# A change to a kernel

A Trainium2 kernel in Tile. Each change is traced through the code before it is run; then its result is given, and at the end why.

## The reference

~~~python
import numpy as np
import jax
import jax.numpy as jnp
def _softmax(x, axis=-1):
    return jax.nn.softmax(x, axis=axis)
def _gelu(x):
    return jax.nn.gelu(x, approximate=True)
def _silu(x):
    return jax.nn.silu(x)
def _sigmoid(x):
    return jax.nn.sigmoid(x)
def _layernorm(x, axis=-1, eps=1e-05):
    m = jnp.mean(x, axis=axis, keepdims=True)
    v = jnp.var(x, axis=axis, keepdims=True)
    return (x - m) / jnp.sqrt(v + eps)
def _scatter_add(tgt, idx, src, axis=0):
    return tgt.at[idx].add(src)
def _segment_sum(src, seg, n):
    return jax.ops.segment_sum(src, seg, n)
kernel_name = 'mk_hybrid_d1_jaxref_r4_d09ad8'
def setup_inputs(seed: int=0):
    np.random.seed(seed)
    _w = jnp.asarray
    def _L0_attn_a_setup():
        import jax, jax.numpy as jnp
        import numpy as np
        HEADS = 32
        key = jax.random.key(seed)
        ks = jax.random.split(key, 5)
        H = 1024
        B, S = (2, 512)
        w_scale = 1.0 / np.sqrt(H)
        return {'x': jax.random.normal(ks[0], (B, S, H), dtype=jnp.float32), 'attn_qkvw': jax.random.normal(ks[1], (H, 3 * H), dtype=jnp.float32) * w_scale, 'attn_qkvb': jax.random.normal(ks[2], (3 * H,), dtype=jnp.float32) * 0.02, 'attn_ow': jax.random.normal(ks[3], (H, H), dtype=jnp.float32) * w_scale, 'attn_ob': jax.random.normal(ks[4], (H,), dtype=jnp.float32) * 0.02}
    _L0_attn_a_in = _L0_attn_a_setup()
    def _L0_attn_b_setup():
        import jax, jax.numpy as jnp
        import numpy as np
        HDC_DIM = 1024
        N_HEADS = 4
        HEAD_DIM = HDC_DIM // N_HEADS
        def _ste_sign(w):
            alpha = jnp.mean(jnp.abs(w), axis=-1, keepdims=True)
            hard = alpha * jnp.sign(w)
            hard = jnp.where(hard == 0, alpha, hard)
            return jax.lax.stop_gradient(hard - w) + w
        key = jax.random.key(seed)
        kx, kq, kk, kv = jax.random.split(key, 4)
        B, T = (4, 512)
        x = jax.random.normal(kx, (B, T, HDC_DIM), dtype=jnp.float32)
        bv_q = jax.random.normal(kq, (N_HEADS, HEAD_DIM), dtype=jnp.float32) * 0.02
        bv_k = jax.random.normal(kk, (N_HEADS, HEAD_DIM), dtype=jnp.float32) * 0.02
        bv_v = jax.random.normal(kv, (N_HEADS, HEAD_DIM), dtype=jnp.float32) * 0.02
        return {'x': x, 'bv_q': bv_q, 'bv_k': bv_k, 'bv_v': bv_v}
    _L0_attn_b_in = _L0_attn_b_setup()
    def _L0_ffn_setup():
        import jax, jax.numpy as jnp
        import numpy as np
        IN_F = 1024
        OUT_F = 1024
        N_CLUSTERS = 64
        THRESHOLD = 0.01
        TEMPERATURE = 0.1
        BATCH, SEQ = (4, 512)
        key = jax.random.key(seed)
        k1, k2, k3, k4, k5 = jax.random.split(key, 5)
        s = 1.0 / np.sqrt(IN_F)
        return {'input': jax.random.normal(k1, (BATCH, SEQ, IN_F), dtype=jnp.float32), 'weight': jax.random.normal(k2, (OUT_F, IN_F), dtype=jnp.float32) * s, 'bias': jax.random.uniform(k3, (OUT_F,), dtype=jnp.float32, minval=-s, maxval=s), 'centroids': jax.random.normal(k4, (N_CLUSTERS, IN_F), dtype=jnp.float32) * s, 'assignments': jax.random.randint(k5, (OUT_F,), 0, N_CLUSTERS, dtype=jnp.int32)}
    _L0_ffn_in = _L0_ffn_setup()
    _d = {'L0_attn_a_x': _L0_attn_a_in['x'], 'L0_attn_a_attn_qkvw': _L0_attn_a_in['attn_qkvw'], 'L0_attn_a_attn_qkvb': _L0_attn_a_in['attn_qkvb'], 'L0_attn_a_attn_ow': _L0_attn_a_in['attn_ow'], 'L0_attn_a_attn_ob': _L0_attn_a_in['attn_ob'], 'L0_attn_b_bv_q': _L0_attn_b_in['bv_q'], 'L0_attn_b_bv_k': _L0_attn_b_in['bv_k'], 'L0_attn_b_bv_v': _L0_attn_b_in['bv_v'], 'L0_ffn_weight': _L0_ffn_in['weight'], 'L0_ffn_bias': _L0_ffn_in['bias'], 'L0_ffn_centroids': _L0_ffn_in['centroids'], 'L0_ffn_assignments': _L0_ffn_in['assignments']}
    _x0 = _d['L0_attn_a_x']
    _d['L0_attn_a_x'] = jax.random.normal(jax.random.fold_in(jax.random.key(seed), 1), (8, 512, 1024), dtype=_x0.dtype)
    del _x0
    return _d
def reference(L0_attn_a_x, L0_attn_a_attn_qkvw, L0_attn_a_attn_qkvb, L0_attn_a_attn_ow, L0_attn_a_attn_ob, L0_attn_b_bv_q, L0_attn_b_bv_k, L0_attn_b_bv_v, L0_ffn_weight, L0_ffn_bias, L0_ffn_centroids, L0_ffn_assignments):
    def _L0_attn_a_ref(x, attn_qkvw, attn_qkvb, attn_ow, attn_ob):
        import jax, jax.numpy as jnp
        import numpy as np
        HEADS = 32
        B, S, H = x.shape
        hd = H // HEADS
        scale = 1.0 / np.sqrt(hd)
        qkv = x @ attn_qkvw + attn_qkvb
        qkv = qkv.reshape(B, S, 3, HEADS, hd)
        q = jnp.transpose(qkv[:, :, 0], (0, 2, 1, 3))
        k = jnp.transpose(qkv[:, :, 1], (0, 2, 1, 3))
        v = jnp.transpose(qkv[:, :, 2], (0, 2, 1, 3))
        scores = jnp.einsum('bhqd,bhkd->bhqk', q, k) * scale
        probs = jax.nn.softmax(scores, axis=-1)
        ctx = jnp.einsum('bhqk,bhkd->bhqd', probs, v)
        ctx = jnp.transpose(ctx, (0, 2, 1, 3)).reshape(B, S, H)
        return ctx @ attn_ow + attn_ob
    def _L0_attn_b_ref(x, bv_q, bv_k, bv_v):
        import jax, jax.numpy as jnp
        import numpy as np
        HDC_DIM = 1024
        N_HEADS = 4
        HEAD_DIM = HDC_DIM // N_HEADS
        def _ste_sign(w):
            alpha = jnp.mean(jnp.abs(w), axis=-1, keepdims=True)
            hard = alpha * jnp.sign(w)
            hard = jnp.where(hard == 0, alpha, hard)
            return jax.lax.stop_gradient(hard - w) + w
        B, T, D = x.shape
        H, HD = (N_HEADS, HEAD_DIM)
        scale = HD ** (-0.5)
        q_bind = _ste_sign(bv_q)
        k_bind = _ste_sign(bv_k)
        v_bind = _ste_sign(bv_v)
        xh = x.reshape(B, T, H, HD)
        Q = xh * q_bind
        K = xh * k_bind
        V = xh * v_bind
        scores = jnp.einsum('bthd,bshd->bhts', Q, K) * scale
        causal = jnp.tril(jnp.ones((T, T), dtype=bool))
        attn = jnp.where(causal, jax.nn.sigmoid(scores * 4.0), 0.0)
        out = jnp.einsum('bhts,bshd->bthd', attn, V)
        return out.reshape(B, T, D)
    def _L0_ffn_ref(input, weight, bias, centroids, assignments):
        import jax, jax.numpy as jnp
        import numpy as np
        IN_F = 1024
        OUT_F = 1024
        N_CLUSTERS = 64
        THRESHOLD = 0.01
        TEMPERATURE = 0.1
        BATCH, SEQ = (4, 512)
        shape = input.shape
        x = input.reshape(-1, shape[-1])
        dots = jax.nn.softmax(x @ centroids.T / TEMPERATURE, axis=-1)
        hits = dots > THRESHOLD
        query_sel = jnp.any(hits, axis=1)
        cluster_sel = jnp.any(hits, axis=0)
        row_sel = cluster_sel[assignments]
        dense = x @ weight.T + bias
        out = jnp.where(query_sel[:, None] & row_sel[None, :], dense, jnp.zeros((), dense.dtype))
        return out.reshape(*shape[:-1], -1)
    x = L0_attn_a_x
    x = x + _L0_attn_a_ref(_layernorm(x, axis=-1), L0_attn_a_attn_qkvw, L0_attn_a_attn_qkvb, L0_attn_a_attn_ow, L0_attn_a_attn_ob)
    x = x + _L0_ffn_ref(_layernorm(x, axis=-1), L0_ffn_weight, L0_ffn_bias, L0_ffn_centroids, L0_ffn_assignments)
    x = x + _L0_attn_b_ref(_layernorm(x, axis=-1), L0_attn_b_bv_q, L0_attn_b_bv_k, L0_attn_b_bv_v)
    x = x + _L0_ffn_ref(_layernorm(x, axis=-1), L0_ffn_weight, L0_ffn_bias, L0_ffn_centroids, L0_ffn_assignments)
    return x
_drawn_inputs = setup_inputs
def setup_inputs(seed=0):
    import zlib
    import numpy as np
    out = dict(_drawn_inputs(seed))
    spreads = {}
    factors = {'L0_attn_b_bv_q': 64.0, 'L0_attn_b_bv_k': 64.0}
    for name, (base, spread) in spreads.items():
        noise = np.random.default_rng([zlib.crc32(name.encode()), seed]).standard_normal(out[name].shape)
        drawn = base * np.exp(spread * noise) if base else spread * noise
        out[name] = jnp.asarray(drawn.astype(out[name].dtype))
    for name, factor in factors.items():
        out[name] = (out[name] * factor).astype(out[name].dtype)
    return out
~~~

## The kernel

This version passes the check below.

~~~python
from contextlib import ExitStack
import numpy as np
import concourse.bass as bass
import concourse.tile as tile
from concourse import mybir
from concourse.bass import ts
from concourse.masks import make_identity
from concourse._compat import with_exitstack
F32 = mybir.dt.float32
I32 = mybir.dt.int32
AF = mybir.ActivationFunctionType
ALU = mybir.AluOpType
AX = mybir.AxisListType
PSUM = bass.MemoryType.PSUM
DRAM = bass.MemoryType.DRAM
P = 128
B, S, H = 8, 512, 1024
NT = B * S
NC = H // P
TPB = S // P
NTILE = NT // P
HEADS_A, HD_A = 32, 32
GH = P // HD_A
SCALE_A = 1.0 / float(np.sqrt(HD_A))
HEADS_B, HD_B = 4, 256
SIG_SCALE = 4.0 * HD_B ** -0.5
NCL = 64
THRESHOLD = 0.01
INV_TEMP = 1.0 / 0.1
EPS = 1e-5
class Consts:
    def __init__(self, nc, pool):
        self.ident = pool.tile([P, P], F32, name="ident")
        make_identity(nc, self.ident)
        self.eps = pool.tile([P, 1], F32, name="eps")
        nc.vector.memset(self.eps, EPS)
        self.ones = pool.tile([P, P], F32, name="ones")
        nc.vector.memset(self.ones, 1.0)
def layernorm(nc, pool, cst, tiles, outs):
    n = len(tiles)
    mv = pool.tile([P, n, 2], F32, tag="ln_mv", name="ln_mv")
    for i, x in enumerate(tiles):
        st = pool.tile([P, 2, 6], F32, tag="ln_st", name="ln_st")
        for j in range(2):
            nc.vector.bn_stats(st[:, j, :], x[:, ts(j, H // 2)])
        nc.vector.bn_aggr(mv[:, i, :], st)
    rstd = pool.tile([P, n], F32, tag="ln_rstd", name="ln_rstd")
    nc.scalar.activation(rstd, mv[:, :, 1], AF.Sqrt, bias=cst.eps)
    nc.vector.reciprocal(rstd, rstd)
    for i, (x, o) in enumerate(zip(tiles, outs)):
        nc.vector.tensor_scalar(o, x, mv[:, i, 0:1], rstd[:, i : i + 1], ALU.subtract, ALU.mult)
def transpose_rows(nc, psum, cst, src, dst):
    for half in range(2):
        tp = psum.tile([P, 4, P], F32, tag="tp", name="tp")
        for j in range(4):
            nc.tensor.transpose(tp[:, j, :], src[:, ts(half * 4 + j, P)], cst.ident)
        if half == 0:
            nc.vector.tensor_copy(dst[:, 0:4, :], tp)
        else:
            nc.scalar.copy(dst[:, 4:8, :], tp)
def softmax_attention(ctx, tc, cst, x, qkvw, qkvb, ow, ob, x1):
    nc = tc.nc
    ctx = ctx.enter_context(ExitStack())
    def sb(name, bufs):
        return ctx.enter_context(tc.tile_pool(name=name, bufs=bufs, reuse_waits="tile"))
    def ps(name, bufs):
        return ctx.enter_context(tc.tile_pool(name=name, bufs=bufs, space=PSUM, reuse_waits="tile"))
    fixed, big, wpool, xpool, small = sb("a_fixed", 1), sb("a_big", 2), sb("a_w", 2), sb("a_x", 3), sb("a_small", 6)
    qk, vp, pp, ptp = sb("a_qk", 2), sb("a_v", 2), sb("a_p", 6), sb("a_pt", 2)
    ps_s, ps_t, ps_m = ps("a_ps_s", 2), ps("a_ps_t", 2), ps("a_ps_m", 2)
    qkvb_s = fixed.tile([P, 3 * NC], F32, name="qkvb_s")
    nc.sync.dma_start(qkvb_s, qkvb)
    ow_s = fixed.tile([P, NC, H], F32, name="ow_s")
    ob_s = fixed.tile([P, H], F32, name="ob_s")
    w_view = qkvw.rearrange("(c p) n -> p c n", p=P)
    def load_norm(b):
        xT = big.tile([P, NC, S], F32, tag="xT", name=f"xT_{b}")
        for i in range(TPB):
            xt = xpool.tile([P, H], F32, tag="x", name=f"x_{b}_{i}")
            nc.sync.dma_start(xt, x[ts(b * TPB + i, P), :])
            layernorm(nc, small, cst, [xt], [xt])
            transpose_rows(nc, ps_t, cst, xt, xT[:, :, ts(i, P)])
        return xT
    def load_weights(g):
        ws = []
        for t in range(3):
            w = wpool.tile([P, NC, P], F32, tag=f"w{t}", name=f"w{t}_{g}")
            nc.sync.dma_start(w, w_view[:, :, ts(t * NC + g, P)])
            ws.append(w)
        return ws
    def project(g, ws, xT):
        outs = []
        for t in range(3):
            acc = ps_m.tile([P, S], F32, tag="mm", name="mm")
            for c in range(NC):
                nc.tensor.matmul(acc, ws[t][:, c, :], xT[:, c, :], start=(c == 0), stop=(c == NC - 1))
            bias = qkvb_s[:, t * NC + g : t * NC + g + 1]
            o = qk.tile([P, S], F32, tag=f"qkv{t}", name=f"qkv{t}")
            if t == 0:
                nc.vector.tensor_scalar(o, acc, bias, SCALE_A, ALU.add, ALU.mult)
            else:
                nc.scalar.activation(o, acc, AF.Identity, bias=bias)
            outs.append(o)
        tp = ps_t.tile([P, TPB, P], F32, tag="tp", name="tp")
        for k in range(TPB):
            nc.tensor.transpose(tp[:, k, :], outs[2][:, ts(k, P)], cst.ident)
        v = vp.tile([P, TPB, P], F32, tag="v", name="v")
        nc.vector.tensor_copy(v, tp)
        return outs[0], outs[1], v
    def attend(qT, kT, v, ctxT_g):
        for qt in range(TPB):
            scs = []
            for hp in range(GH // 2):
                sc = ps_s.tile([P, 2, S], F32, tag="sc", name="sc")
                for j in range(2):
                    rows = ts(hp * 2 + j, HD_A)
                    nc.tensor.matmul(sc[:, j, :], qT[rows, ts(qt, P)], kT[rows, :], start=True, stop=True)
                scs.append(sc)
            pT = ptp.tile([P, GH, TPB, P], F32, tag="pT", name="pT")
            for hp, sc in enumerate(scs):
                nmax = small.tile([P, 2], F32, tag="nmax", name="nmax")
                nc.vector.tensor_reduce(nmax, sc, AX.X, ALU.max, negate=True)
                den = small.tile([P, 2], F32, tag="den", name="den")
                probs = []
                for j in range(2):
                    p = pp.tile([P, S], F32, tag="p", name="p")
                    nc.scalar.activation(
                        p, sc[:, j, :], AF.Exp, bias=nmax[:, j : j + 1], accum_out=den[:, j : j + 1]
                    )
                    probs.append(p)
                nc.vector.reciprocal(den, den)
                for j, p in enumerate(probs):
                    nc.vector.tensor_scalar_mul(p, p, den[:, j : j + 1])
                    tp = ps_t.tile([P, TPB, P], F32, tag="tp", name="tp")
                    for k in range(TPB):
                        nc.tensor.transpose(tp[:, k, :], p[:, ts(k, P)], cst.ident)
                    if j == 0:
                        nc.vector.tensor_copy(pT[:, hp * 2 + j, :, :], tp)
                    else:
                        nc.scalar.copy(pT[:, hp * 2 + j, :, :], tp)
            av = ps_m.tile([P, P], F32, tag="mm", name="av")
            for k in range(TPB):
                for h in range(GH):
                    rows = ts(h, HD_A)
                    nc.tensor.matmul(
                        av[rows, :], v[:, k, rows], pT[:, h, k, :], start=(k == 0), stop=(k == TPB - 1)
                    )
            nc.scalar.copy(ctxT_g[:, ts(qt, P)], av)
    def project_out(b, ctxT):
        for i in range(TPB):
            xt = xpool.tile([P, H], F32, tag="x", name=f"r_{b}_{i}")
            nc.sync.dma_start(xt, x[ts(b * TPB + i, P), :])
            nc.gpsimd.tensor_tensor(xt, xt, ob_s, ALU.add)
            for half in range(2):
                acc = ps_m.tile([P, S], F32, tag="mm", name="mm")
                for c in range(NC):
                    nc.tensor.matmul(
                        acc, ctxT[:, c, ts(i, P)], ow_s[:, c, ts(half, S)], start=(c == 0), stop=(c == NC - 1)
                    )
                nc.vector.tensor_tensor(xt[:, ts(half, S)], acc, xt[:, ts(half, S)], ALU.add)
            nc.gpsimd.dma_start(x1[b][ts(i, P), :], xt)
    for pair in range(B // 2):
        bs = (2 * pair, 2 * pair + 1)
        xTs = [load_norm(b) for b in bs]
        ctxTs = [big.tile([P, NC, S], F32, tag="ctxT", name=f"ctxT_{b}") for b in bs]
        steps = [(g, j) for g in range(NC) for j in range(2)]
        ws, ahead = None, None
        for n in range(len(steps) + 1):
            now = ahead
            if n < len(steps):
                g, j = steps[n]
                if j == 0:
                    ws = load_weights(g)
                ahead = (g, j, project(g, ws, xTs[j]))
            if pair == 0 and n == 0:
                nc.sync.dma_start(ow_s, ow.rearrange("(c p) n -> p c n", p=P))
                nc.sync.dma_start(ob_s, ob.partition_broadcast(P))
            if now is not None:
                g, j, qkv = now
                attend(*qkv, ctxTs[j][:, g, :])
        for j, b in enumerate(bs):
            project_out(b, ctxTs[j])
class Ffn:
    def __init__(self, ctx, tc, cst, wT, bias, cT, assign):
        self.tc, self.cst, self.assign = tc, cst, assign
        nc = tc.nc
        pool = ctx.enter_context(tc.tile_pool(name="f_fixed", bufs=1, reuse_waits="tile"))
        self.cT = pool.tile([P, NC, NCL], F32, name="cT_s")
        nc.sync.dma_start(self.cT, cT.rearrange("(c p) n -> p c n", p=P))
        self.wT = pool.tile([P, NC, H], F32, name="wT_s")
        for c in range(NC):
            nc.sync.dma_start(self.wT[:, c, :], wT[ts(c, P), :])
        self.bias = pool.tile([P, H], F32, name="fb_s")
        nc.sync.dma_start(self.bias, bias.partition_broadcast(P))
        self.row_sel = pool.tile([P, H], F32, name="row_sel")
        self.query_sel = pool.tile([P, NTILE], F32, name="query_sel")
        self.hits = pool.tile([P, NCL], F32, name="hits")
    def run(self, x, dense_tile, dense_done):
        nc, cst = self.tc.nc, self.cst
        with ExitStack() as ctx:
            def sb(name, bufs):
                return ctx.enter_context(self.tc.tile_pool(name=name, bufs=bufs, reuse_waits="tile"))
            def ps(name, bufs):
                return ctx.enter_context(self.tc.tile_pool(name=name, bufs=bufs, space=PSUM, reuse_waits="tile"))
            xpool, tpool, small = sb("f_x", 3), sb("f_xT", 2), sb("f_small", 4)
            ps_t, ps_g, ps_d = ps("f_ps_t", 2), ps("f_ps_g", 2), ps("f_ps_d", 4)
            for t in range(NTILE):
                xt = xpool.tile([P, H], F32, tag="x", name=f"fx_{t}")
                nc.sync.dma_start(xt, x[t // TPB][ts(t % TPB, P), :])
                layernorm(nc, small, cst, [xt], [xt])
                xT = tpool.tile([P, NC, P], F32, tag="xT", name=f"fxT_{t}")
                transpose_rows(nc, ps_t, cst, xt, xT)
                logits = ps_g.tile([P, NCL], F32, tag="g", name="logits")
                for c in range(NC):
                    nc.tensor.matmul(logits, xT[:, c, :], self.cT[:, c, :], start=(c == 0), stop=(c == NC - 1))
                nmax = small.tile([P, 1], F32, tag="nmax", name="nmax")
                nc.vector.tensor_reduce(nmax, logits, AX.X, ALU.max)
                nc.vector.tensor_scalar_mul(nmax, nmax, -INV_TEMP)
                e = small.tile([P, NCL], F32, tag="e", name="e")
                den = small.tile([P, 1], F32, tag="den", name="den")
                nc.scalar.activation(e, logits, AF.Exp, bias=nmax, scale=INV_TEMP, accum_out=den)
                nc.vector.reciprocal(den, den)
                nc.vector.tensor_scalar(e, e, den, THRESHOLD, ALU.mult, ALU.is_gt)
                nc.vector.tensor_reduce(self.query_sel[:, t : t + 1], e, AX.X, ALU.max)
                if t == 0:
                    nc.vector.tensor_copy(self.hits, e)
                else:
                    nc.vector.tensor_max(self.hits, self.hits, e)
                d = dense_tile(t)
                for half in range(2):
                    cols = ts(half, S)
                    acc = ps_d.tile([P, S], F32, tag="d", name="acc")
                    for c in range(NC):
                        nc.tensor.matmul(acc, xT[:, c, :], self.wT[:, c, cols], start=(c == 0), stop=(c == NC - 1))
                    nc.vector.tensor_tensor(d[:, cols], acc, self.bias[:, cols], ALU.add)
                dense_done(t, d)
            self._rows(xpool, small, ps_g, ps_d)
    def _rows(self, pool, small, ps_g, ps_d):
        nc = self.tc.nc
        cluster = small.tile([NCL, 1], I32, tag="iota", name="cluster")
        nc.gpsimd.iota(cluster, pattern=[[0, 1]], base=0, channel_multiplier=1)
        cluster_f = small.tile([NCL, 1], F32, tag="iota_f", name="cluster_f")
        nc.vector.tensor_copy(cluster_f, cluster)
        assign = pool.tile([NCL, H], I32, tag="x", name="assign")
        nc.sync.dma_start(assign, self.assign.partition_broadcast(NCL))
        one_hot = pool.tile([NCL, H], F32, tag="x", name="one_hot")
        nc.vector.tensor_copy(one_hot, assign)
        nc.vector.tensor_scalar(one_hot, one_hot, cluster_f, None, ALU.is_equal)
        count = ps_g.tile([NCL, P], F32, tag="g", name="count")
        nc.tensor.matmul(count, self.hits, self.cst.ones, start=True, stop=True)
        cluster_sel = small.tile([NCL, P], F32, tag="e", name="cluster_sel")
        nc.vector.tensor_scalar(cluster_sel, count, 0.0, None, ALU.is_gt)
        for half in range(2):
            acc = ps_d.tile([P, S], F32, tag="d", name="acc")
            nc.tensor.matmul(acc, cluster_sel, one_hot[:, ts(half, S)], start=True, stop=True)
            nc.vector.tensor_copy(self.row_sel[:, ts(half, S)], acc)
    def gate(self, t, d, x):
        nc = self.tc.nc
        nc.vector.scalar_tensor_tensor(d, d, self.query_sel[:, t : t + 1], self.row_sel, ALU.mult, ALU.mult)
        nc.gpsimd.tensor_tensor(x, x, d, ALU.add)
def ste_sign(nc, pool, w, n, name):
    parts = w.shape[0]
    alpha = pool.tile([parts, n], F32, name=f"alpha_{name}")
    nc.vector.tensor_reduce(alpha, w, AX.X, ALU.add, apply_absolute_value=True)
    nc.vector.tensor_scalar_mul(alpha, alpha, 1.0 / HD_B)
    hard = pool.tile([parts, n, HD_B], F32, name=f"hard_{name}")
    nc.vector.tensor_scalar(hard, w, 0.0, 2.0, ALU.is_ge, ALU.mult)
    for h in range(n):
        nc.vector.tensor_scalar(hard[:, h, :], hard[:, h, :], -1.0, alpha[:, h : h + 1], ALU.add, ALU.mult)
    nc.vector.tensor_tensor(hard, hard, w, ALU.subtract)
    nc.vector.tensor_tensor(hard, hard, w, ALU.add)
    return hard
def bindings(tc, cst, pool, bv_q, bv_k, bv_v):
    nc = tc.nc
    qk_bind = pool.tile([P, NC], F32, name="qk_bind")
    v_bind = pool.tile([P, HEADS_B, HD_B], F32, name="v_bind")
    with ExitStack() as ctx:
        prep = ctx.enter_context(tc.tile_pool(name="prep", bufs=1, reuse_waits="tile"))
        psum = ctx.enter_context(tc.tile_pool(name="prep_ps", bufs=2, space=PSUM, reuse_waits="tile"))
        binds = []
        for name, src in (("q", bv_q), ("k", bv_k)):
            w = prep.tile([HEADS_B, 1, HD_B], F32, name=f"w_{name}")
            nc.sync.dma_start(w[:, 0, :], src)
            binds.append(ste_sign(nc, prep, w, 1, name))
        qkb = prep.tile([HEADS_B, HD_B], F32, name="qkb")
        nc.vector.tensor_tensor(qkb, binds[0][:, 0, :], binds[1][:, 0, :], ALU.mult)
        for j in range(2):
            tp = psum.tile([P, HEADS_B], F32, tag="tp", name="tp")
            nc.tensor.transpose(tp, qkb[:, ts(j, P)], cst.ident[:HEADS_B, :HEADS_B])
            nc.vector.tensor_copy(qk_bind.rearrange("p (h j) -> p h j", j=2)[:, :, j], tp)
        w = prep.tile([P, HEADS_B, HD_B], F32, name="w_v")
        nc.sync.dma_start(w.rearrange("p h d -> p (h d)"), bv_v.rearrange("h d -> (h d)").partition_broadcast(P))
        nc.vector.tensor_copy(v_bind, ste_sign(nc, prep, w, HEADS_B, "v"))
    return qk_bind, v_bind.rearrange("p h d -> p (h d)")
def sigmoid_attention(ctx, tc, cst, ffn, x1, dense, qk_bind, v_bind, x3):
    nc = tc.nc
    ctx = ctx.enter_context(ExitStack())
    def sb(name, bufs):
        return ctx.enter_context(tc.tile_pool(name=name, bufs=bufs, reuse_waits="tile"))
    def ps(name, bufs):
        return ctx.enter_context(tc.tile_pool(name=name, bufs=bufs, space=PSUM, reuse_waits="tile"))
    big, kpool, apool, dpool, lpool, small = (
        sb("c_big", 2), sb("c_k", 1), sb("c_a", 3), sb("c_d", 2), sb("c_l", 2), sb("c_small", 4)
    )
    ps_t, ps_s, ps_o = ps("c_ps_t", 2), ps("c_ps_s", 3), ps("c_ps_o", 2)
    for b in range(B):
        x2 = big.tile([P, TPB, H], F32, tag="x2", name=f"x2_{b}")
        xT = big.tile([P, NC, S], F32, tag="xT", name=f"cxT_{b}")
        v = big.tile([P, TPB, H], F32, tag="v", name=f"cv_{b}")
        for i in range(TPB):
            t = b * TPB + i
            nc.sync.dma_start(x2[:, i, :], x1[b][ts(i, P), :])
            d = dpool.tile([P, H], F32, tag="d", name=f"d_{t}")
            nc.sync.dma_start(d, dense[b][ts(i, P), :])
            ffn.gate(t, d, x2[:, i, :])
            xn = lpool.tile([P, H], F32, tag="xn", name=f"xn_{t}")
            layernorm(nc, small, cst, [x2[:, i, :]], [xn])
            transpose_rows(nc, ps_t, cst, xn, xT[:, :, ts(i, P)])
            nc.gpsimd.tensor_tensor(v[:, i, :], xn, v_bind, ALU.mult)
        kT = kpool.tile([P, NC, S], F32, tag="kT", name=f"kT_{b}")
        for c in range(NC):
            nc.scalar.activation(kT[:, c, :], xT[:, c, :], AF.Copy, scale=qk_bind[:, c : c + 1])
        for hp in range(HEADS_B // 2):
            ats = []
            for h in (2 * hp, 2 * hp + 1):
                at = apool.tile([P, TPB, S], F32, tag="at", name=f"at_{b}_{h}")
                for i in range(TPB):
                    n = S - i * P
                    sc = ps_s.tile([P, S], F32, tag="sc", name="sc")
                    for c in range(2):
                        nc.tensor.matmul(
                            sc[:, :n], kT[:, 2 * h + c, ts(i, P)], xT[:, 2 * h + c, i * P :],
                            start=(c == 0), stop=(c == 1),
                        )
                    nc.scalar.activation(at[:, i, i * P :], sc[:, :n], AF.Sigmoid, scale=SIG_SCALE)
                    nc.gpsimd.affine_select(
                        out=at[:, i, ts(i, P)], in_=at[:, i, ts(i, P)], pattern=[[1, P]],
                        compare_op=ALU.is_ge, fill=0.0, base=0, channel_multiplier=-1,
                    )
                ats.append(at)
            cols = ts(hp, 2 * HD_B)
            for j in range(TPB):
                acc = ps_o.tile([P, 2, HD_B], F32, tag="o", name="acc")
                for k, at in enumerate(ats):
                    for i in range(j + 1):
                        nc.tensor.matmul(
                            acc[:, k, :], at[:, i, ts(j, P)], v[:, i, ts(2 * hp + k, HD_B)],
                            start=(i == 0), stop=(i == j),
                        )
                nc.vector.tensor_tensor(
                    x2[:, j, cols], acc.rearrange("p k d -> p (k d)"), x2[:, j, cols], ALU.add
                )
        for i in range(TPB):
            nc.gpsimd.dma_start(x3[b][ts(i, P), :], x2[:, i, :])
@with_exitstack
def block_kernel(ctx, tc, x, qkvw, qkvb, ow, ob, bv_q, bv_k, bv_v, wT, fbias, cT, assign, out):
    nc = tc.nc
    const = ctx.enter_context(tc.tile_pool(name="const", bufs=1))
    dram = ctx.enter_context(tc.tile_pool(name="dram", bufs=1, space=DRAM))
    cst = Consts(nc, const)
    qk_bind, v_bind = bindings(tc, cst, const, bv_q, bv_k, bv_v)
    x1 = [dram.tile([S, H], F32, name=f"x1_{b}") for b in range(B)]
    dense = [dram.tile([S, H], F32, name=f"dense_{b}") for b in range(B)]
    x3 = [dram.tile([S, H], F32, name=f"x3_{b}") for b in range(B)]
    with ExitStack() as stage:
        softmax_attention(stage, tc, cst, x, qkvw, qkvb, ow, ob, x1)
    ffn = Ffn(ctx, tc, cst, wT, fbias, cT, assign)
    with tc.tile_pool(name="b_dense", bufs=3, reuse_waits="tile") as dpool:
        ffn.run(
            x1,
            lambda t: dpool.tile([P, H], F32, tag="d", name=f"bd_{t}"),
            lambda t, d: nc.gpsimd.dma_start(dense[t // TPB][ts(t % TPB, P), :], d),
        )
    with ExitStack() as stage:
        sigmoid_attention(stage, tc, cst, ffn, x1, dense, qk_bind, v_bind, x3)
    with tc.tile_pool(name="d_dense", bufs=1, reuse_waits="tile") as dpool:
        kept = [dpool.tile([P, H], F32, tag=f"d{t}", name=f"dd_{t}") for t in range(NTILE)]
        ffn.run(x3, lambda t: kept[t], lambda t, d: None)
        with tc.tile_pool(name="d_x", bufs=4, reuse_waits="tile") as xpool:
            for t in range(NTILE):
                xt = xpool.tile([P, H], F32, tag="x", name=f"dx_{t}")
                nc.sync.dma_start(xt, x3[t // TPB][ts(t % TPB, P), :])
                ffn.gate(t, kept[t], xt)
                nc.scalar.dma_start(out[ts(t, P), :], xt)
def kernel(**inputs):
    import concourse.bacc as bacc
    from concourse.bass_utils import run_bass_kernel_spmd
    a = {k: np.asarray(v) for k, v in inputs.items()}
    arrays = {
        "x": a["L0_attn_a_x"].reshape(NT, H),
        "qkvw": a["L0_attn_a_attn_qkvw"],
        "qkvb": a["L0_attn_a_attn_qkvb"].reshape(3 * NC, P).T,
        "ow": a["L0_attn_a_attn_ow"],
        "ob": a["L0_attn_a_attn_ob"],
        "bv_q": a["L0_attn_b_bv_q"],
        "bv_k": a["L0_attn_b_bv_k"],
        "bv_v": a["L0_attn_b_bv_v"],
        "wT": a["L0_ffn_weight"].T,
        "fbias": a["L0_ffn_bias"],
        "cT": a["L0_ffn_centroids"].T,
        "assign": a["L0_ffn_assignments"],
    }
    arrays = {f"in_{k}": np.ascontiguousarray(v) for k, v in arrays.items()}
    nc = bacc.Bacc("TRN2", target_bir_lowering=False, num_devices=1)
    args = [
        nc.dram_tensor(k, v.shape, mybir.dt.from_np(v.dtype), kind="ExternalInput").ap() for k, v in arrays.items()
    ]
    args.append(nc.dram_tensor("out_x", (NT, H), F32, kind="ExternalOutput").ap())
    with tile.TileContext(nc) as tc:
        block_kernel(tc, *args)
    r = run_bass_kernel_spmd(nc, [arrays], core_ids=[0])
    return r.results[0]["out_x"].reshape(B, S, H)
~~~

## The check

Each version is built for the chip and then run in the instruction-level simulator with its race detector on. The run must end, and the outputs must be finite and agree with the reference within bounds. A version can fail by a data race, a semaphore race, a deadlock, NaN or inf, wrong values, a read of memory that it has not written, or a refusal by the build. The simulator fills memory that was never written with NaN and refuses most reads of bytes that still belong to an earlier tile. Tile gives a tile its slot at its first write; tiles of one tag take their slots in the order in which the code first writes them, while other ready work may be reordered; a deadlock over slots is found when the kernel is built. The race detector takes semaphore waits and drains, with what follows from them, as order. Queue order serves between TensorE's matmuls and transposes, except in the row-tile case below; on another engine it does not order a compute instruction's write after an earlier compute instruction's read, whatever the distance. It also counts as data races, when nothing orders them, two engines on one PSUM bank and 32-partition quadrant, reads included; two matmuls from different row tiles of one tiling mode into one bank and quadrant; and two Pool instructions in which different Q7 cores both read or both write the same 16 partitions, the cores being counted from each operand's start partition. A wait on an engine's compute instruction covers its earlier compute instructions. Most reads of SBUF or PSUM bytes last written under another tensor's name are refused, padding included.

## Change 1, to the kernel above

~~~diff
--- before.py
+++ after.py
@@ -1,4 +1,6 @@
+from collections import deque
 from contextlib import ExitStack
+from functools import partial
 import numpy as np
 import concourse.bass as bass
 import concourse.tile as tile
@@ -7,6 +9,7 @@
 from concourse.masks import make_identity
 from concourse._compat import with_exitstack
 F32 = mybir.dt.float32
+BF16 = mybir.dt.bfloat16
 I32 = mybir.dt.int32
 AF = mybir.ActivationFunctionType
 ALU = mybir.AluOpType
@@ -58,128 +61,271 @@
             nc.vector.tensor_copy(dst[:, 0:4, :], tp)
         else:
             nc.scalar.copy(dst[:, 4:8, :], tp)
-def softmax_attention(ctx, tc, cst, x, qkvw, qkvb, ow, ob, x1):
+class Filler:
+    def __init__(self):
+        self.queue, self.done = deque(), set()
+    def add(self, pieces, mark=None):
+        self.queue.extend(pieces)
+        if mark is not None:
+            self.queue.append((0.0, mark))
+    def _run_one(self):
+        weight, what = self.queue.popleft()
+        if callable(what):
+            what()
+        else:
+            self.done.add(what)
+        return weight
+    def total(self):
+        return sum(w for w, _ in self.queue)
+    def take(self, budget):
+        while self.queue and budget > 1e-6:
+            budget -= self._run_one()
+    def until(self, mark):
+        while mark not in self.done:
+            self._run_one()
+def softmax_attention(ctx, tc, cst, x, qkvw, qkvb, vb, ow, ob, x1):
     nc = tc.nc
     ctx = ctx.enter_context(ExitStack())
     def sb(name, bufs):
         return ctx.enter_context(tc.tile_pool(name=name, bufs=bufs, reuse_waits="tile"))
     def ps(name, bufs):
         return ctx.enter_context(tc.tile_pool(name=name, bufs=bufs, space=PSUM, reuse_waits="tile"))
-    fixed, big, wpool, xpool, small = sb("a_fixed", 1), sb("a_big", 2), sb("a_w", 2), sb("a_x", 3), sb("a_small", 6)
-    qk, vp, pp, ptp = sb("a_qk", 2), sb("a_v", 2), sb("a_p", 6), sb("a_pt", 2)
-    ps_s, ps_t, ps_m = ps("a_ps_s", 2), ps("a_ps_t", 2), ps("a_ps_m", 2)
+    fixed, big, wpool, xpool, rpool = sb("a_fixed", 1), sb("a_big", 2), sb("a_w", 2), sb("a_x", 4), sb("a_r", 2)
+    small, qkpool, vpool, ptp, tmp = sb("a_small", 4), sb("a_qk", 3), sb("a_v", 3), sb("a_pt", 2), sb("a_tmp", 2)
+    ps_s, ps_a, ps_m = ps("a_ps_s", 1), ps("a_ps_a", 1), ps("a_ps_m", 2)
     qkvb_s = fixed.tile([P, 3 * NC], F32, name="qkvb_s")
     nc.sync.dma_start(qkvb_s, qkvb)
+    vb_s = fixed.tile([P, H], F32, name="vb_s")
     ow_s = fixed.tile([P, NC, H], F32, name="ow_s")
     ob_s = fixed.tile([P, H], F32, name="ob_s")
+    ident_h = fixed.tile([P, P], BF16, name="ident_h")
+    nc.vector.tensor_copy(ident_h, cst.ident)
+    ones_h = fixed.tile([P, P], BF16, name="ones_h")
+    nc.vector.memset(ones_h, 1.0)
+    parts = [fixed.tile([P, TPB, GH, HD_A], BF16, name=f"parts_{i}") for i in range(2)]
+    for t in parts:
+        nc.vector.memset(t, 0.0)
     w_view = qkvw.rearrange("(c p) n -> p c n", p=P)
-    def load_norm(b):
-        xT = big.tile([P, NC, S], F32, tag="xT", name=f"xT_{b}")
-        for i in range(TPB):
-            xt = xpool.tile([P, H], F32, tag="x", name=f"x_{b}_{i}")
-            nc.sync.dma_start(xt, x[ts(b * TPB + i, P), :])
-            layernorm(nc, small, cst, [xt], [xt])
-            transpose_rows(nc, ps_t, cst, xt, xT[:, :, ts(i, P)])
-        return xT
-    def load_weights(g):
+    xTs, ctxTs, state = {}, {}, {}
+    filler = Filler()
+    def norm_tasks(b):
+        xTs[b] = big.tile([P, NC, S], F32, tag="xT", name=f"xT_{b}")
+        tiles = [xpool.tile([P, H], F32, tag="x", name=f"x_{b}_{i}") for i in range(TPB)]
+        st = {}
+        def load():
+            for i, t in enumerate(tiles):
+                nc.sync.dma_start(t, x[ts(b * TPB + i, P), :])
+        def stats(i):
+            if i == 0:
+                st["mv"] = small.tile([P, TPB, 2], F32, tag="ln_mv", name="ln_mv")
+            part = small.tile([P, 2, 6], F32, tag="ln_st", name="ln_st")
+            for j in range(2):
+                nc.vector.bn_stats(part[:, j, :], tiles[i][:, ts(j, H // 2)])
+            nc.vector.bn_aggr(st["mv"][:, i, :], part)
+        def root():
+            st["rstd"] = small.tile([P, TPB], F32, tag="ln_rstd", name="ln_rstd")
+            nc.scalar.activation(st["rstd"], st["mv"][:, :, 1], AF.Sqrt, bias=cst.eps)
+            nc.vector.reciprocal(st["rstd"], st["rstd"])
+        def scale(i):
+            nc.vector.tensor_scalar(
+                tiles[i], tiles[i], st["mv"][:, i, 0:1], st["rstd"][:, i : i + 1], ALU.subtract, ALU.mult
+            )
+        def half(i, k):
+            def go():
+                tp = ps_m.tile([P, 4, P], F32, tag="mm", name="tp")
+                for j in range(4):
+                    nc.tensor.transpose(tp[:, j, :], tiles[i][:, ts(k * 4 + j, P)], cst.ident)
+                dst = xTs[b][:, ts(k, 4), ts(i, P)]
+                if k == 0:
+                    nc.vector.tensor_copy(dst, tp)
+                else:
+                    nc.scalar.copy(dst, tp)
+            return go
+        side = [load] + [partial(stats, i) for i in range(TPB)] + [root] + [partial(scale, i) for i in range(TPB)]
+        return side, [(0.45, half(i, k)) for i in range(TPB) for k in range(2)]
+    def load_weights(n):
+        g = n % NC
         ws = []
         for t in range(3):
-            w = wpool.tile([P, NC, P], F32, tag=f"w{t}", name=f"w{t}_{g}")
+            w = wpool.tile([P, NC, P], F32, tag=f"w{t}", name=f"w{t}_{n}")
             nc.sync.dma_start(w, w_view[:, :, ts(t * NC + g, P)])
             ws.append(w)
-        return ws
-    def project(g, ws, xT):
-        outs = []
-        for t in range(3):
-            acc = ps_m.tile([P, S], F32, tag="mm", name="mm")
-            for c in range(NC):
-                nc.tensor.matmul(acc, ws[t][:, c, :], xT[:, c, :], start=(c == 0), stop=(c == NC - 1))
-            bias = qkvb_s[:, t * NC + g : t * NC + g + 1]
-            o = qk.tile([P, S], F32, tag=f"qkv{t}", name=f"qkv{t}")
-            if t == 0:
-                nc.vector.tensor_scalar(o, acc, bias, SCALE_A, ALU.add, ALU.mult)
-            else:
-                nc.scalar.activation(o, acc, AF.Identity, bias=bias)
-            outs.append(o)
-        tp = ps_t.tile([P, TPB, P], F32, tag="tp", name="tp")
-        for k in range(TPB):
-            nc.tensor.transpose(tp[:, k, :], outs[2][:, ts(k, P)], cst.ident)
-        v = vp.tile([P, TPB, P], F32, tag="v", name="v")
-        nc.vector.tensor_copy(v, tp)
-        return outs[0], outs[1], v
-    def attend(qT, kT, v, ctxT_g):
+        state[n] = {"w": ws}
+    def project_pieces(n):
+        b, g = divmod(n, NC)
+        st, pieces = state[n], []
+        def qk(t, c):
+            def go():
+                if c == 0:
+                    st["acc"] = ps_m.tile([P, S], F32, tag="mm", name="mm")
+                nc.tensor.matmul(st["acc"], st["w"][t][:, c, :], xTs[b][:, c, :], start=(c == 0), stop=(c == NC - 1))
+                if c == NC - 1:
+                    bias = qkvb_s[:, t * NC + g : t * NC + g + 1]
+                    o = qkpool.tile([P, S], F32, tag=f"qk{t}", name=f"qk{t}_{n}")
+                    if t == 0:
+                        nc.vector.tensor_scalar(o, st["acc"], bias, SCALE_A, ALU.add, ALU.mult)
+                    else:
+                        nc.scalar.activation(o, st["acc"], AF.Identity, bias=bias)
+                    st["q" if t == 0 else "k"] = o
+            return go
+        def v(i, half):
+            def go():
+                if i == 0 and half == 0:
+                    st["acc"] = ps_m.tile([P, TPB, P], F32, tag="mm", name="mm")
+                for c in range(half * 4, half * 4 + 4):
+                    nc.tensor.matmul(
+                        st["acc"][:, i, :], xTs[b][:, c, ts(i, P)], st["w"][2][:, c, :],
+                        start=(c == 0), stop=(c == NC - 1),
+                    )
+                if i == TPB - 1 and half == 1:
+                    o = vpool.tile([P, TPB, P], F32, tag="v", name=f"v_{n}")
+                    bias = vb_s[:, ts(g, P)].unsqueeze(1).to_broadcast([P, TPB, P])
+                    nc.vector.tensor_tensor(o, st["acc"], bias, ALU.add)
+                    st["v"] = o
+            return go
+        for t in range(2):
+            pieces += [(0.86, qk(t, c)) for c in range(NC)]
+        pieces += [(0.87, v(i, half)) for i in range(TPB) for half in range(2)]
+        return pieces
+    def out_pieces(b, k):
+        i, half = divmod(k, 2)
+        st = {}
+        def mm(c):
+            def go():
+                if c == 0:
+                    if half == 0:
+                        st["r"] = rpool.tile([P, H], F32, tag="r", name=f"r_{b}_{i}")
+                        nc.sync.dma_start(st["r"], x[ts(b * TPB + i, P), :])
+                        nc.gpsimd.tensor_tensor(st["r"], st["r"], ob_s, ALU.add)
+                        state[("r", b, i)] = st["r"]
+                    st["acc"] = ps_m.tile([P, S], F32, tag="mm", name="mm")
+                nc.tensor.matmul(
+                    st["acc"], ctxTs[b][:, c, ts(i, P)], ow_s[:, c, ts(half, S)], start=(c == 0), stop=(c == NC - 1)
+                )
+                if c == NC - 1:
+                    r = state[("r", b, i)]
+                    nc.vector.tensor_tensor(r[:, ts(half, S)], st["acc"], r[:, ts(half, S)], ALU.add)
+                    if half == 1:
+                        nc.gpsimd.dma_start(x1[b][ts(i, P), :], state.pop(("r", b, i)))
+            return go
+        return [(0.86, mm(c)) for c in range(NC)]
+    def rows_step(n, qt):
+        st = state[n]
+        if qt == 0:
+            st["nmax"] = small.tile([P, TPB, GH], F32, tag="nmax", name=f"nmax_{n}")
+        sc = ps_s.tile([P, GH, S], F32, tag="sc", name="sc")
+        for h in range(GH):
+            rows = ts(h, HD_A)
+            nc.tensor.matmul(sc[:, h, :], st["q"][rows, ts(qt, P)], st["k"][rows, :], start=True, stop=True)
+        nc.vector.tensor_reduce(st["nmax"][:, qt, :], sc, AX.X, ALU.max, negate=True)
+    def split_max(n):
+        st = state[n]
+        part, rest = parts[n % 2], small.tile([P, TPB, GH], F32, tag="rest", name="rest")
+        nc.vector.tensor_copy(part[:, :, :, 0], st["nmax"])
+        nc.vector.tensor_tensor(rest, st["nmax"], part[:, :, :, 0], ALU.subtract)
+        nc.vector.tensor_copy(part[:, :, :, 1], rest)
+        nc.vector.tensor_tensor(rest, rest, part[:, :, :, 1], ALU.subtract)
+        nc.vector.tensor_copy(part[:, :, :, 2], rest)
+    def turn_max(n):
+        st = state[n]
+        tp = ps_m.tile([P, TPB, P], BF16, tag="mm", name="tpm")
         for qt in range(TPB):
-            scs = []
-            for hp in range(GH // 2):
-                sc = ps_s.tile([P, 2, S], F32, tag="sc", name="sc")
-                for j in range(2):
-                    rows = ts(hp * 2 + j, HD_A)
-                    nc.tensor.matmul(sc[:, j, :], qT[rows, ts(qt, P)], kT[rows, :], start=True, stop=True)
-                scs.append(sc)
-            pT = ptp.tile([P, GH, TPB, P], F32, tag="pT", name="pT")
-            for hp, sc in enumerate(scs):
-                nmax = small.tile([P, 2], F32, tag="nmax", name="nmax")
-                nc.vector.tensor_reduce(nmax, sc, AX.X, ALU.max, negate=True)
-                den = small.tile([P, 2], F32, tag="den", name="den")
-                probs = []
-                for j in range(2):
-                    p = pp.tile([P, S], F32, tag="p", name="p")
-                    nc.scalar.activation(
-                        p, sc[:, j, :], AF.Exp, bias=nmax[:, j : j + 1], accum_out=den[:, j : j + 1]
-                    )
-                    probs.append(p)
-                nc.vector.reciprocal(den, den)
-                for j, p in enumerate(probs):
-                    nc.vector.tensor_scalar_mul(p, p, den[:, j : j + 1])
-                    tp = ps_t.tile([P, TPB, P], F32, tag="tp", name="tp")
-                    for k in range(TPB):
-                        nc.tensor.transpose(tp[:, k, :], p[:, ts(k, P)], cst.ident)
-                    if j == 0:
-                        nc.vector.tensor_copy(pT[:, hp * 2 + j, :, :], tp)
-                    else:
-                        nc.scalar.copy(pT[:, hp * 2 + j, :, :], tp)
-            av = ps_m.tile([P, P], F32, tag="mm", name="av")
-            for k in range(TPB):
-                for h in range(GH):
-                    rows = ts(h, HD_A)
-                    nc.tensor.matmul(
-                        av[rows, :], v[:, k, rows], pT[:, h, k, :], start=(k == 0), stop=(k == TPB - 1)
-                    )
-            nc.scalar.copy(ctxT_g[:, ts(qt, P)], av)
-    def project_out(b, ctxT):
-        for i in range(TPB):
-            xt = xpool.tile([P, H], F32, tag="x", name=f"r_{b}_{i}")
-            nc.sync.dma_start(xt, x[ts(b * TPB + i, P), :])
-            nc.gpsimd.tensor_tensor(xt, xt, ob_s, ALU.add)
-            for half in range(2):
-                acc = ps_m.tile([P, S], F32, tag="mm", name="mm")
-                for c in range(NC):
-                    nc.tensor.matmul(
-                        acc, ctxT[:, c, ts(i, P)], ow_s[:, c, ts(half, S)], start=(c == 0), stop=(c == NC - 1)
-                    )
-                nc.vector.tensor_tensor(xt[:, ts(half, S)], acc, xt[:, ts(half, S)], ALU.add)
-            nc.gpsimd.dma_start(x1[b][ts(i, P), :], xt)
-    for pair in range(B // 2):
-        bs = (2 * pair, 2 * pair + 1)
-        xTs = [load_norm(b) for b in bs]
-        ctxTs = [big.tile([P, NC, S], F32, tag="ctxT", name=f"ctxT_{b}") for b in bs]
-        steps = [(g, j) for g in range(NC) for j in range(2)]
-        ws, ahead = None, None
-        for n in range(len(steps) + 1):
-            now = ahead
-            if n < len(steps):
-                g, j = steps[n]
-                if j == 0:
-                    ws = load_weights(g)
-                ahead = (g, j, project(g, ws, xTs[j]))
-            if pair == 0 and n == 0:
+            nc.tensor.transpose(tp[:, qt, :], parts[n % 2][:, qt, :, :].rearrange("p h c -> p (h c)"), ident_h)
+        st["shift"] = small.tile([P, S], BF16, tag="shift", name=f"shift_{n}")
+        nc.scalar.copy(st["shift"], tp.rearrange("p t q -> p (t q)"))
+    def keys_step(n, kt):
+        st = state[n]
+        sc = ps_s.tile([P, GH, S], F32, tag="sc", name="sc")
+        for h in range(GH):
+            rows = ts(h, HD_A)
+            nc.tensor.matmul(sc[:, h, :], st["k"][rows, ts(kt, P)], st["q"][rows, :], start=True, stop=False)
+        for h in range(GH):
+            rows = ts(h, HD_A)
+            nc.tensor.matmul(sc[:, h, :], ones_h[rows, :], st["shift"][rows, :], start=False, stop=True)
+        pT = ptp.tile([P, GH, S], F32, tag="pT", name=f"pT_{n}_{kt}")
+        nc.scalar.activation(pT, sc, AF.Exp)
+        st["pT", kt] = pT
+    def values_step(n, kt):
+        st = state[n]
+        if kt == 0:
+            st["av"] = ps_a.tile([P, S], F32, tag="av", name="av")
+            st["den"] = ps_a.tile([P, S], F32, tag="den", name="den")
+        pT, ends = st.pop(("pT", kt)), dict(start=(kt == 0), stop=(kt == TPB - 1))
+        for h in range(GH):
+            rows = ts(h, HD_A)
+            nc.tensor.matmul(st["av"][rows, :], st["v"][:, kt, rows], pT[:, h, :], **ends)
+        for h in range(GH):
+            nc.tensor.matmul(st["den"][ts(h, HD_A), :], cst.ones[:, :HD_A], pT[:, h, :], **ends)
+    def normalize(n):
+        b, g = divmod(n, NC)
+        if g == 0:
+            ctxTs[b] = big.tile([P, NC, S], F32, tag="ctxT", name=f"ctxT_{b}")
+        st = state.pop(n)
+        rden = tmp.tile([P, S], F32, tag="rden", name="rden")
+        nc.vector.reciprocal(rden, st["den"])
+        nc.vector.tensor_tensor(ctxTs[b][:, g, :], st["av"], rden, ALU.mult)
+    units = B * NC
+    side = deque()
+    def between(share):
+        if side:
+            side.popleft()()
+        filler.take(share)
+    with tc.manual_schedule():
+        load_weights(0)
+        tasks, pieces = norm_tasks(0)
+        for task in tasks + [piece for _, piece in pieces]:
+            task()
+        nc.sync.dma_start(vb_s, vb.partition_broadcast(P))
+        load_weights(1)
+        for n in range(2):
+            for _, piece in project_pieces(n):
+                piece()
+            if n == 0:
                 nc.sync.dma_start(ow_s, ow.rearrange("(c p) n -> p c n", p=P))
                 nc.sync.dma_start(ob_s, ob.partition_broadcast(P))
-            if now is not None:
-                g, j, qkv = now
-                attend(*qkv, ctxTs[j][:, g, :])
-        for j, b in enumerate(bs):
-            project_out(b, ctxTs[j])
+            if n == 0:
+                load_weights(2)
+        for n in range(-1, units):
+            b, g = divmod(n, NC)
+            ahead = n + 2
+            if n >= 0 and ahead + 1 < units:
+                load_weights(ahead + 1)
+            if n >= 0 and b + 1 < B:
+                if g == 1:
+                    tasks, turns = norm_tasks(b + 1)
+                    side.extend(tasks)
+                if g == 4:
+                    filler.add(turns)
+            if n >= 0 and ahead < units:
+                filler.add(project_pieces(ahead), mark=ahead)
+            m = n - 1
+            if m >= NC:
+                filler.add(out_pieces(m // NC - 1, m % NC))
+            share = filler.total() / 8
+            for i in range(TPB):
+                if n + 1 < units:
+                    rows_step(n + 1, i)
+                if i == 0 and n >= 1:
+                    values_step(n - 1, TPB - 1)
+                    normalize(n - 1)
+                between(share)
+                if n >= 0:
+                    keys_step(n, i)
+                    if i > 0:
+                        values_step(n, i - 1)
+                if i == TPB - 1 and n + 1 < units:
+                    split_max(n + 1)
+                between(share)
+            if ahead < units and n >= 0:
+                filler.until(ahead)
+            if n + 1 < units:
+                turn_max(n + 1)
+        values_step(units - 1, TPB - 1)
+        normalize(units - 1)
+        filler.add(out_pieces(B - 2, NC - 1))
+        for k in range(NC):
+            filler.add(out_pieces(B - 1, k))
+        filler.take(1e9)
 class Ffn:
     def __init__(self, ctx, tc, cst, wT, bias, cT, assign):
         self.tc, self.cst, self.assign = tc, cst, assign
@@ -353,7 +499,7 @@
         for i in range(TPB):
             nc.gpsimd.dma_start(x3[b][ts(i, P), :], x2[:, i, :])
 @with_exitstack
-def block_kernel(ctx, tc, x, qkvw, qkvb, ow, ob, bv_q, bv_k, bv_v, wT, fbias, cT, assign, out):
+def block_kernel(ctx, tc, x, qkvw, qkvb, vb, ow, ob, bv_q, bv_k, bv_v, wT, fbias, cT, assign, out):
     nc = tc.nc
     const = ctx.enter_context(tc.tile_pool(name="const", bufs=1))
     dram = ctx.enter_context(tc.tile_pool(name="dram", bufs=1, space=DRAM))
@@ -363,7 +509,7 @@
     dense = [dram.tile([S, H], F32, name=f"dense_{b}") for b in range(B)]
     x3 = [dram.tile([S, H], F32, name=f"x3_{b}") for b in range(B)]
     with ExitStack() as stage:
-        softmax_attention(stage, tc, cst, x, qkvw, qkvb, ow, ob, x1)
+        softmax_attention(stage, tc, cst, x, qkvw, qkvb, vb, ow, ob, x1)
     ffn = Ffn(ctx, tc, cst, wT, fbias, cT, assign)
     with tc.tile_pool(name="b_dense", bufs=3, reuse_waits="tile") as dpool:
         ffn.run(
@@ -390,6 +536,7 @@
         "x": a["L0_attn_a_x"].reshape(NT, H),
         "qkvw": a["L0_attn_a_attn_qkvw"],
         "qkvb": a["L0_attn_a_attn_qkvb"].reshape(3 * NC, P).T,
+        "vb": a["L0_attn_a_attn_qkvb"][2 * H :],
         "ow": a["L0_attn_a_attn_ow"],
         "ob": a["L0_attn_a_attn_ob"],
         "bv_q": a["L0_attn_b_bv_q"],
~~~

### Trace

1. The diff in order.
- Imports add `deque` and `partial`; `BF16` is a new dtype.
- `Filler` is a FIFO of weighted closures and marks.
- Pools: `ps_s` bufs 1 holds `sc` [P,4,512] fp32, `ps_a` bufs 1 holds `av` and `den`, `ps_m` bufs 2 holds `mm`. SBUF pools are resized, with `a_r` and `a_tmp` added.
- Fixed tiles: `vb_s`, `ident_h`, `ones_h`, `parts_0/1`.
- `norm_tasks`, `project_pieces` and `out_pieces` return closures, and `load_weights` stores its tiles in `state`.
- `rows_step`, `split_max`, `turn_max`, `keys_step`, `values_step` and `normalize` replace `attend`.
- A driver runs under `tc.manual_schedule()`; `block_kernel` and `arrays` gain `vb`.

2. PSUM space. `sc` is 4*512*4 = 8192 bytes, 4 banks. `av` and `den` take one each, and `mm` takes two. The total is 8 of 8. The bf16 `tpm` is 1024 bytes under tag `mm` and fits its bank.

3. SBUF space, bytes per partition, each tile rounded up to 32.
- const: 512+32+512+32+4096 = 5184.
- fixed: 96+4096+32768+4096+256+256+2048 = 43616.
- `a_big`: 2*(16384+16384) = 65536. `a_w`: 24576. `a_x`: 16384. `a_r`: 8192.
- small: 4*(32+64+32+64+64+1024) = 5120.
- `a_qk`: 12288. `a_v`: 6144. `a_pt`: 16384. `a_tmp`: 4096.

The sum is 207520. The Trainium skill's SBUF page gives 224 KiB less 16 KiB of scratch, about 208 KiB, so about 5,300 remain.

4. Do row tiles collide in `rows_step`? `sc[:, h, :]` is bank h and its operands sit on partitions 32h. Row tile h therefore writes only bank h, and with one slot that pairing never changes. In `keys_step` the second pass, `ones_h[rows, :]` with `start=False`, uses the same row tile and the same bank. The first pass's `start=True` sets bits for all 512 columns of that bank, so the bf16 pass adds in fp32. No other group opens there between.

5. Does the shift carry the right value? `parts` is [q, qt, h, 32] with columns 0, 1, 2 written and the other 29 zeroed by the opening memset. The transpose puts (h, c) on partition 32h+c and the query on the free axis. A 32-row matmul with ones sums the three bf16 parts, restoring about 24 bits of `-max`. `sc` in `keys_step` is [key, query], so the shift per query column is right, and `Exp` sees values near or below 0.

6. Bf16 transposes into PSUM. Each writes 128 two-byte elements from offset qt*256 bytes. The skill's PSUM page says unit step, even runs and 4-byte starts land at their own addresses. The ScalarE copy only reads PSUM, and its bf16 write goes to SBUF.

7. `split_max` order on VectorE. The copy of `rest` into column 1 is followed by an in-place subtraction that rewrites `rest`. Is that write after the copy's read? The subtraction also reads `part[:, :, :, 1]`, which the copy wrote, so its read-after-write wait covers the copy. The next writer of the same `parts` buffer is unit n+2, whose write is tracked against `turn_max`'s TensorE reads.

8. `values_step`. `av[rows, :]` is column tile h with K=128, one row tile throughout. `start` at kt 0 clears only quadrant h, as the skill's PSUM page gives the zero region. `den` is the same with `cst.ones[:, :HD_A]`, so each of 32 rows holds the key sum. `normalize` has one PSUM input per VectorE instruction.

9. pT slots, bufs 2. For n=5: keys(5,0) follows values(4,3) and normalize(4). keys(5,2) reuses the slot of keys(5,0), whose values(5,0) was issued at i=1. At the end, values(63,3) runs after the loop. `av`/`den` of unit n are first written at i=1, after normalize(n-1) at i=0.

10. Does the filler really finish each iteration? `share` is total/8 and there are eight `between` calls. Each takes at least share-1e-6, so at most 8e-6 could remain, less than any piece's weight. Only a zero-weight mark may stay, and `until` takes it. At n=-1 nothing is queued and `take(0)` does nothing.

11. q/k/v slots, bufs 3. At iteration n the filler writes unit n+2 over unit n-1. The last q/k read of n-1 is keys(n-1,3), one iteration back. The last v read is values(n-1,3) at i=0, issued before the first `between`. rows_step(n+1) finds its q/k, since the previous `until` forced it. Prologue units 0 and 1 cover n=-1 and n=0.

12. Weights, bufs 2. load 2 follows project(0). At n=0 load 3 takes the slot of 1, projected already. At n=1 load 4 takes 2's, finished by `until(2)`. n=60 loads 63, the last.

13. Norm pipeline. For batch b+1 the ten side tasks start at g=1: eight pop there, two at g=2. The transposes enter at g=4, and project(8(b+1)) enters at g=6, behind them in FIFO. The old xT slot belongs to batch b-1, last projected at n=8b-3. The four `x` tiles reload at g=1, long after their previous transposes.

14. ctxT, bufs 2. normalize(7) runs at n=8, and out_pieces(0,0) starts at n=9. out_pieces(0,7) is added at n=16 and fully issued there, while ctxT_2 is first written by normalize(16) at n=17. n=63 adds (6,6); the tail adds (6,7) and batch 7. `r` passes from even k to odd k through `state`.

15. `mm` slots. Only one filler accumulator can be open; `turn_max` takes the other slot and frees it with its copy before any later `mm`. All waits point backwards in issue order, so no cycle appears.

16. v projection. Four groups share a bank, each with `start` at c=0, but group i ends its eight matmuls before i+1 clears the bits, and data survives clearing. `vb` is entry four in both `arrays` and the signature; it is loaded to `vb_s` before unit 0's v. Feature slice g*128 matches `w2`.

17. Weighing. No step leaves a fault. The riskiest access is the mixed fp32/bf16 accumulation in `sc`, closed by bank h belonging to row tile h alone. The remaining doubt is how `manual_schedule` itself behaves, whose lines are not printed. The forecast is a pass.

Verdict before the run: it passes the check (chance of passing: 82 in 100).

### Result

The version passed the check. It also gave the right result on a Trainium2 chip.

## Why change 1 passed

A near version produced NaN or inf:

~~~text
NonfiniteError: x1_6_127 has 131072 nan elements, 100%
~~~

From that version to this one:

~~~diff
--- before.py
+++ after.py
@@ -284,5 +284,6 @@
                 nc.sync.dma_start(ow_s, ow.rearrange("(c p) n -> p c n", p=P))
                 nc.sync.dma_start(ob_s, ob.partition_broadcast(P))
-            load_weights(n + 2)
+            if n == 0:
+                load_weights(2)
         for n in range(-1, units):
             b, g = divmod(n, NC)
@@ -322,8 +323,8 @@
         values_step(units - 1, TPB - 1)
         normalize(units - 1)
+        filler.add(out_pieces(B - 2, NC - 1))
+        for k in range(NC):
+            filler.add(out_pieces(B - 1, k))
         filler.take(1e9)
-        for k in range(NC):
-            for _, piece in out_pieces(B - 1, k):
-                piece()
 class Ffn:
     def __init__(self, ctx, tc, cst, wT, bias, cT, assign):
~~~

The place that most easily breaks is the end of the filler pipeline. Inside the loop `m = n - 1` and `filler.add(out_pieces(m // NC - 1, m % NC))`. The last trip is n=63, so m stops at 62, which gives batch 6, k=6. Piece (6,7) would need m=63, which the loop never reaches. By `i, half = divmod(k, 2)` it is i=3, half=1, and only `if half == 1` stores to `x1[b][ts(i, P), :]`. `filler.add(out_pieces(B - 2, NC - 1))` supplies it.

The near version lacks that line. Rows 384 to 511 of batch 6 stay unwritten: 128 * 1024 = 131072 elements, exactly the message's count in `x1_6_127`. The reader is likely `nc.sync.dma_start(xt, x[t // TPB][ts(t % TPB, P), :])` at t=27; the message names only the tensor. The rule comes from the check: memory never written holds NaN.

The other differing lines move batch 7's pieces into the filler, in the same order, and change the weight loads: `load_weights(n + 2)` loaded unit 3 in the prologue, and the loop loaded it again at n=0. The message ties no failure to that. Here `load_weights(2)` runs once, and the loop loads 3 to 63.

The score banks hold too: `sc[:, h, :]` is 512 fp32, one bank per row tile, the separation the Trainium skill's PSUM page asks for.

The trace in hindsight. Step 14 decided it: it counted n=63 as adding (6,6) and gave (6,7) and batch 7 to the tail, the piece whose absence made the near version read NaN. Step 12 covered the changed weight loads, with unit 2 loaded once and 63 loaded last. Steps 2 and 3 recount to 8 banks, 207520 bytes and about 5,300 left. Step 17 left `manual_schedule` open because its lines are not printed; the pass settles that doubt for this kernel in the simulator, and the separate chip run gave the right result. Steps 13 to 15 likewise lean on issue order being kept under that call.

To carry over. When per-tile output work is delayed behind a software pipeline, compute the last index the loop issues and check that the tail issues every remaining piece, especially the one that carries the store.
